# A change to a kernel

A Trainium2 kernel in raw Bass for eight cores. Each change is traced through the code before it is run; then its result is given, and at the end why.

## The inputs

From the reference program:

~~~python
kernel_name = 'mk_seq_postln_d1_jaxref_1024_f1c22a'
~~~

The reference program's inputs, by name, type and shape, before any split over the cores:

~~~text
L0_attn_src: float32 [2, 8192, 1024]
L0_attn_ln1_g: float32 [1024]
L0_attn_ln1_b: float32 [1024]
L0_attn_ln2_g: float32 [1024]
L0_attn_ln2_b: float32 [1024]
L0_attn_W1: float32 [1024, 4096]
L0_attn_b1: float32 [4096]
L0_attn_W2: float32 [4096, 1024]
L0_attn_b2: float32 [1024]
L0_ffn_Wg: float32 [8, 1024]
L0_ffn_bg: float32 [8]
L0_ffn_w1: float32 [8, 2048, 1024]
L0_ffn_w2: float32 [8, 1024, 1024]
~~~

## The kernel

This version passes the check below. Parts that the changes do not touch are left out, as marked.

~~~python
import numpy as np
import ml_dtypes
import concourse.bass as bass
import concourse.mybir as mybir
from concourse.bass_utils import run_bass_kernel_spmd
F32 = mybir.dt.float32
BF16 = mybir.dt.bfloat16
I32 = mybir.dt.int32
U32 = mybir.dt.uint32
AF = mybir.ActivationFunctionType
ALU = mybir.AluOpType
AX = mybir.AxisListType
NCORES = 8
T = 2048
HALO = 256
TH = T + 2 * HALO
D = 1024
DC = 8
H = 16
S = 8192
DFF = 4096
NHC = DFF // 128
NT = T // 128
NKT = TH // 128
NB = NT // 2
E = 8
MDFF = 2048
LN_EPS = 1e-5
CAP = 640
CT = CAP // 128
CH = CAP // 2
NSLOT = E * CAP
ROW = 1088
BIG = 4096.0
W_CT = 512
W_F = 520
W_S = 528
W_T = 536
PRE = (1, 4)
NOS = 5
SBUF_BASE = 16512
SBUF_END = 229376 - 64
class Ctr:
    def __init__(self, nc, name):
        self.h = nc.alloc_semaphore(name)
        self.n = 0
    def inc(self, instr, k=1):
        instr.then_inc(self.h, k)
        self.n += k
        return (self.h, self.n)
    def now(self):
        return (self.h, self.n)
class Bump:
    def __init__(self, lo, hi):
        self.at, self.hi = lo, hi
    def take(self, nbytes):
        o = (self.at + 31) // 32 * 32
        self.at = o + nbytes
        assert self.at <= self.hi, (self.at, self.hi)
        return o
class Builder:
    def __init__(self):
        nc = self.nc = bass.Bass("TRN2", target_bir_lowering=False)
        assert nc.sbuf_base <= SBUF_BASE, nc.sbuf_base
        self.te, self.ve, self.se, self.sy, self.ge = nc.tensor, nc.vector, nc.scalar, nc.sync, nc.gpsimd
# ... lines 66 to 75 left out
    def wait(self, eng, *toks):
        for tok in toks:
            if tok is None:
                continue
            h, n = tok
            key = (eng.engine, id(h))
            if self.seen.get(key, 0) >= n:
                continue
            self.seen[key] = n
            eng.wait_ge(h, n)
    def dram(self):
        nc = self.nc
        def ext(name, shape, dt=F32):
            return nc.dram_tensor(name, shape, dt, kind="ExternalInput").ap()
# ... lines 90 to 100 left out
        self.d_sut = ext("sut", [128, 128], BF16)
        self.d_vones = ext("vones", [128, NKT], BF16)
        self.d_misc = ext("misc", [128, 48])
        self.d_out = nc.dram_tensor("out", [T, D], F32, kind="ExternalOutput").ap()
        self.d_y = nc.dram_tensor("y_d", [T, D], F32, kind="Internal").ap()
        self.d_acc = nc.dram_tensor("acc_d", [T, D], F32, kind="Internal").ap()
        self.d_pw1 = nc.dram_tensor("pw1_d", [len(PRE), 128, DC, MDFF], BF16, kind="Internal").ap()
        self.d_pw2 = nc.dram_tensor("pw2_d", [len(PRE), 128, DC, D], BF16, kind="Internal").ap()
        self.d_xg = nc.dram_tensor("xg_d", [NSLOT, ROW // 2], I32, kind="Internal").ap()
    def sbuf(self):
        nc = self.nc
        def at(name, shape, dt, off):
            return nc.alloc_sbuf_tensor_at(name, shape, dt, offset=off).ap()
        cb = Bump(SBUF_BASE, SBUF_BASE + 4352)
        def con(name, shape, dt):
            n = int(np.prod(shape[1:])) * (2 if dt == BF16 else 4)
            return at(name, shape, dt, cb.take(n))
        self.IDENT = con("ident_s", [128, 128], BF16)
        self.TRI = con("tri_s", [128, 2, 128], BF16)
        self.SUT = con("sut_s", [128, 128], BF16)
        self.ONESB = con("onesb_s", [128, 128], BF16)
        self.WG = con("wg_s", [128, DC, E], F32)
        self.WGC = con("wgc_s", [128, DC, 2 * E], BF16)
        self.BG = con("bg_s", [128, E], F32)
        self.B1T = con("b1t_s", [128, NHC], F32)
        self.MISC = con("misc_s", [128, 48], F32)
        self.VONES = con("vones_s", [128, NKT], BF16)
        self.CTALL = con("ctall_s", [128, NT, E], F32)
        self.NEGM = con("negm_s", [128, 1], F32)
        self.MROW = con("mrow_s", [128, 1], F32)
        self.MH = con("mh_s", [128, 1], F32)
        self.CZ = con("cz_s", [128, 1], F32)
        self.CO = con("co_s", [128, 1], F32)
        nc.const_aps.register(F32, 0.0, self.CZ)
        nc.const_aps.register(F32, 1.0, self.CO)
        self.BASEC = con("basec_s", [128, E], F32)
        self.FLAG = con("flag_s", [128, 1], I32)
        self.ST = [con(f"st{k}_s", [128, 12], F32) for k in range(4)]
        self.MV = [con(f"mv{k}_s", [128, 2], F32) for k in range(4)]
        self.VE = [con(f"vee{k}_s", [128, 1], F32) for k in range(4)]
        self.RS = [con(f"rs{k}_s", [128, 1], F32) for k in range(4)]
        self.RD = [con(f"rd{k}_s", [128, 6], F32) for k in range(2)]
        g = self.G = {}
        g["l1"] = con("g_l1", [128, E], F32)
        g["lg"] = con("g_lg", [128, E], F32)
        g["srt"] = con("g_srt", [128, E], F32)
        g["ix"] = con("g_ix", [128, E], U32)
        g["ixf"] = con("g_ixf", [128, 2], F32)
        g["mm"] = con("g_mm", [128, 2], F32)
        g["oh"] = con("g_oh", [128, 2, E], F32)
        g["ohm"] = con("g_ohm", [128, 2, E], F32)
        g["ind"] = con("g_ind", [128, E], BF16)
        g["df"] = con("g_df", [128, 1], F32)
        g["ex"] = con("g_ex", [128, 1], F32)
        g["w"] = con("g_w", [128, 2], F32)
        g["ow"] = con("g_ow", [128, 2, E], F32)
        g["sl"] = con("g_sl", [128, E], F32)
        g["so"] = con("g_so", [128, 2, E], F32)
        g["sf"] = con("g_sf", [128, 2], F32)
        self.SI = [con(f"si{k}_s", [128, 2], I32) for k in range(2)]
        W1O = SBUF_BASE + 4352
        W2O = W1O + 65536
        RO = W2O + 65536
        self.W1 = at("w1_s", [128, DC, DFF], BF16, W1O)
        self.W2 = at("w2_s", [128, NHC, D], BF16, W2O)
        nb = Bump(RO, SBUF_END)
        u01 = nb.take(2 * 4096)
        g1o = nb.take(4096)
        b1o = nb.take(4096)
        self.G1 = at("g1_s", [128, D], F32, g1o)
        self.B1 = at("b1_s", [128, D], F32, b1o)
        self.UBF = at("ubf", [128, D], BF16, nb.take(2048))
        RA = nb.at
        a = Bump(RA, SBUF_END)
        self.SRCB = at("srcb", [128, 7, DC, 128], BF16, a.take(7 * 2048))
        self.VTOK = at("vtok", [128, 7, 8, 130], BF16, a.take(7 * 2080))
        sfo = a.take(7 * 4096)
        self.SF = at("sf", [128, 7, D], F32, sfo)
        x = Bump(W2O + 49152, W2O + 65536)
        self.ES = at("es", [128, 4, 1280], BF16, x.take(4 * 2560))
        self.TMP = at("tmpa", [128, 2, 384], F32, x.take(2 * 1536))
        self.ONESF = at("onesf_s", [1, 128], F32, x.take(512))
        self.IDENTF = at("identf_s", [128, 128], F32, x.take(512))
        b = Bump(RA, SBUF_END)
        self.HQ = at("hq", [128, NHC, 256], BF16, b.take(16384))
        u3 = b.take(4096)
        self.B2F = at("b2f_s", [3, D], F32, u3)
        self.HII = [at(f"hi{k}", [128, ROW // 2], I32, b.take(ROW * 2)) for k in range(2)]
        self.HI = [x.bitcast(BF16) for x in self.HII]
        self.LO = at("lo", [128, D], BF16, b.take(2048))
        self.G2 = at("g2_s", [128, D], F32, b.take(4096))
        self.B2L = at("b2l_s", [128, D], F32, b.take(4096))
        self.SB = [at(f"sb{k}", [128, D], F32, b.take(4096)) for k in range(2)]
        assert u3 + 4096 + 2 * 2176 + 2048 <= sfo and b.at <= sfo + 4 * 4096
        b.at = sfo + 4 * 4096
        self.UT = at("ut", [128, DC, 256], BF16, b.take(4096))
        u2 = b.take(4096)
        self.U = [at("u0", [128, D], F32, u01), at("u1", [128, D], F32, u01 + 4096),
                  at("u2", [128, D], F32, u2), at("u3", [128, D], F32, u3)]
        hto = b.take(2048)
        self.HT = at("ht", [128, DC, 128], BF16, hto)
        self.UBF1 = at("ubf1", [128, D], BF16, hto)
        self.B2R = at("b2r_s", [3, D], BF16, b.take(2048))
        assert b.at == sfo + 7 * 4096
        self.W1E = [at(f"w1e{k}", [128, DC, MDFF], BF16, W1O + 32768 * k) for k in range(2)]
        self.W2E = [at(f"w2e{k}", [128, DC, D], BF16, W2O + 16384 * k) for k in range(2)]
        w = Bump(W2O + 32768, W2O + 65536)
        self.XT = [at(f"xt{k}", [128, DC, CAP], BF16, w.take(DC * CAP * 2)) for k in range(2)]
        self.AB = at("ab", [128, DC, CAP], BF16, w.take(DC * CAP * 2))
        c = Bump(RO, SBUF_END)
        self.XGI = [at(f"xgs{k}", [128, CT, ROW // 2], I32, c.take(CT * ROW * 2)) for k in range(2)]
        self.GA = [at(f"ga{k}", [128, D], F32, c.take(4096)) for k in range(8)]
        self.OS = [at(f"os{k}", [128, D], F32, c.take(4096)) for k in range(NOS)]
        self.SG = [at(f"sg{k}", [128, CAP], BF16, x.take(CAP * 2)) for k, x in enumerate((w, c))]
        self.XGS = [x.bitcast(BF16) for x in self.XGI]
        self.XGF = [x.bitcast(F32) for x in self.XGI]
        f = Bump(RO, SBUF_END)
        self.FX = at("fx", [128, 4, D], BF16, f.take(8192))
        self.FY = at("fy", [128, 4, D], F32, f.take(16384))
        self.FXT = at("fxt", [128, DC, 512], BF16, f.take(8192))
# ... lines 221 to 223 left out
        self.PS = nc.alloc_psum_tensor("ps", [128, 8, 512], F32).ap()
# ... lines 225 to 227 left out
        self.sT, self.sV, self.sS, self.sP = (Ctr(nc, "s_" + x) for x in "tvsp")
# ... lines 229 to 252 left out
    def preload_set(self, name):
        from concourse.hw_specs import get_activation_tables
        names = list(get_activation_tables(self.nc.m.arch).keys())
        self.se.add_instruction(mybir.InstLoadActFuncSet(
            name=self.nc.get_next_instruction_name(), act_func_set_id=names.index(name),
            ins=[], outs=[]))
    def stats(self, k, src):
        ve, sV = self.ve, self.sV
        ve.bn_stats(self.ST[k][:, 0:6], src[:, 0:512])
        self.wait(ve, sV.inc(ve.bn_stats(self.ST[k][:, 6:12], src[:, 512:1024])))
        self.wait(ve, sV.inc(ve.bn_aggr(self.MV[k], self.ST[k])))
        return sV.inc(ve.tensor_scalar_add(self.VE[k], self.MV[k][:, 1:2], LN_EPS))
    def rstd(self, k, v_ve):
        self.wait(self.ge, v_ve)
        return self.sP.inc(self.ge.tensor_tensor(self.RS[k], self.VE[k], self.MH, ALU.pow))
    def key_blocks(self, kts, hp, n, bank, col):
        mm = None
        for x, kt in enumerate(kts):
            for j in range(n):
                c = col + 128 * (n * x + j)
                mm = self.te.matmul(self.PSB[:, bank, c:c + 128], self.VTOK[:, kt % 7, hp + j, 1:129], self.IDENT,
                                    is_transpose=True, start=True, stop=True)
        return self.sT.inc(mm)
    def key_copy(self, eng, ctr, kts, hp, n, bank, col, *toks):
        self.wait(eng, *toks)
        k = len(kts)
        dst = self.SRCB[:, kts[0] % 7:kts[0] % 7 + k, hp:hp + n, :]
        src = self.PSB[:, bank, col:col + 128 * n * k].rearrange("p (k c n) -> p k c n", k=k, c=n)
        return ctr.inc(eng.tensor_copy(dst, src) if eng is self.ve else eng.copy(dst, src))
    def load_sf(self, kt, *free):
        sy = self.sy
        self.wait(sy, *free)
        self.sf_tok[kt] = self.cSF[kt % 7].inc(
            sy.dma_start(out=self.SF[:, kt % 7], in_=self.d_srcP[128 * kt:128 * kt + 128, :]), 16)
    def build_v(self, kt, *free):
        ge, sl = self.ge, kt % 7
        self.wait(ge, *free)
        self.wait(ge, self.sf_tok[kt], self.v_const)
        ge.tensor_copy(self.VTOK[:, sl, :, 0:130:129], self.VONES[:, kt:kt + 1].unsqueeze(1).broadcast_to([128, 8, 2]))
        self.vt_tok[kt] = self.sP.inc(ge.tensor_copy(
            self.VTOK[:, sl, :, 1:129], self.SF[:, kt % 7].rearrange("p (c n) -> p c n", c=8)))
    def load_w(self, i):
        if i < 8:
            r = self.d_w1.rearrange("(c p) n -> p c n", p=128)
            self.w1_tok = self.cW1.inc(self.ge.dma_start(out=self.W1[:, i, :], in_=r[:, i, :]), 16)
        else:
            j = 4 * (i - 8)
            r = self.d_w2.rearrange("(c p) n -> p c n", p=128)
            g = max(0, i - 13)
            self.w2_tok[g] = self.cW2[g].inc(self.ge.dma_start(out=self.W2[:, j:j + 4, :], in_=r[:, j:j + 4, :]), 16)
    def prologue(self):
        te, ve, se, sy, ge = self.te, self.ve, self.se, self.sy, self.ge
        self.k_tok, self.sf_tok, self.vt_tok, self.w2_tok = {}, {}, {}, {}
        rows = self.d_srcP[0:640, :].rearrange("(k p) n -> p k n", p=128)
        PARTS = ((0, 2), (2, 4), (4, 8))
        def load_part(x):
            lo, hi = (128 * h for h in PARTS[x])
            return self.cF[x].inc(sy.dma_start(out=self.SF[:, 0:5, lo:hi], in_=rows[:, :, lo:hi]), 16)
        d_f = [load_part(0)]
        v_ident = self.cI.inc(sy.dma_start(out=self.IDENT, in_=self.d_ident), 16)
# ... lines 313 to 315 left out
        d_f.append(load_part(2))
        for kt in range(5):
            self.sf_tok[kt] = d_f[2]
        for kt in (5, 6):
            self.load_sf(kt)
        def cast(eng, ctr, x, k0, k1):
            h0, h1 = PARTS[x]
            self.wait(eng, d_f[x])
            return ctr.inc(eng.tensor_copy(
                self.VTOK[:, k0:k1, h0:h1, 1:129],
                self.SF[:, k0:k1, 128 * h0:128 * h1].rearrange("p k (c n) -> p k c n", n=128)))
        ve.memset(self.ONESF, 1.0)
        ve.memset(self.ONESB, 1.0)
# ... lines 329 to 338 left out
        p_one = self.sP.inc(ge.tensor_copy(self.VTOK[:, 0:5, :, 0:130:129],
                                           self.VONES[:, 0:5].unsqueeze(2).unsqueeze(3).broadcast_to([128, 5, 8, 2])))
        self.va_tok = (v_a, p_one)
        for kt in range(5):
            self.vt_tok[kt] = cast(ge, self.sP, 2, kt, kt + 1)
        for kt in (7, 8):
            self.load_sf(kt, v_a, self.vt_tok[kt - 7])
        self.build_v(5)
        self.wait(te, v_a, v_ident)
        t0 = self.key_blocks((0, 1, 2), 0, 2, 0, 0)
        self.wait(te, p_a)
        t1 = self.key_blocks((3, 4), 0, 2, 1, 0)
        k_a = (self.key_copy(se, self.sS, (0, 1, 2), 0, 2, 0, 0, t0), self.key_copy(ve, self.sV, (3, 4), 0, 2, 1, 0, t1))
        self.wait(te, *k_a)
        t = self.sT.inc(te.matmul(self.PS[:, 5, :], self.SRCB[0:64, 2, 0, :], self.SRCB[0:64, 0:4, 0, :],
                                  start=True, stop=True))
        self.wait(te, p_b)
        t0 = self.key_blocks((0, 1, 2), 2, 2, 6, 0)
        t1 = self.key_blocks((3, 4), 2, 2, 7, 0)
        self.wait(ve, t)
        v_m = self.sV.inc(ve.tensor_reduce(self.MROW, self.PS[:, 5, :], AX.X, ALU.max))
        self.k_b = (self.key_copy(se, self.sS, (0, 1, 2), 2, 2, 6, 0, t0),
                    self.key_copy(ve, self.sV, (3, 4), 2, 2, 7, 0, t1))
        def offset():
            self.wait(te, v_m, v_id)
            t = self.sT.inc(te.matmul(self.PS[0:1, 5, 0:128], self.MROW, self.IDENTF, is_transpose=True,
                                      start=True, stop=True))
            self.wait(ve, t)
            v = self.sV.inc(ve.tensor_reduce(self.MROW[0:1, :], self.PS[0:1, 5, 0:128], AX.X, ALU.max))
            self.wait(te, v)
            t = self.sT.inc(te.matmul(self.PS[:, 5, 0:1], self.ONESF, self.MROW[0:1, :], start=True, stop=True))
            self.wait(ve, t)
            return self.sV.inc(ve.tensor_scalar(self.NEGM, self.PS[:, 5, 0:1], -1.0, 24.0, ALU.mult, ALU.add))
        self.offset = offset
    def attention(self):
        te, ve, se, sy, ge = self.te, self.ve, self.se, self.sy, self.ge
        sT, sV, sS, sP = self.sT, self.sV, self.sS, self.sP
        PS, ES = self.PS, self.ES
        NU = NT * 8
        t_qk, t_pv, s_ex, v_mk, v_ev, t_kb, v_kc = {}, {}, {}, {}, {}, {}, {}
        self.wait(ve, self.v_const)
        tri = self.TRI.unsqueeze(1).broadcast_to([128, 2, 2, 128])
        def qk(n):
            i, hp = divmod(n, 8)
            b0 = 3 * (n % 2)
            if i == 0 and hp in (2, 4):
                self.wait(te, *(self.k_b if hp == 2 else self.k_c))
            if i > 0:
                self.wait(te, self.k_tok[i + 4, hp])
            if n >= 2:
                self.wait(te, s_ex[n - 2], v_kc.get(n - 2))
            kt = i + 5
            nk = (0 if hp < 4 else 2) if i == 0 else 1
            if kt < NKT and nk:
                self.wait(te, self.vt_tok[kt])
                t_kb[n] = nk, self.key_blocks((kt,), 2 * hp - 8 if i == 0 else hp, nk, b0 + 1, 256)
            mm = t_e4 = None
            for j, hf in ((4, 0), (1, 1), (0, 0), (2, 1), (1, 0), (3, 1), (2, 0), (4, 1), (3, 0), (0, 1)):
                col = 896 * hf + 128 * j
                if (j, hf) == (0, 1):
                    self.wait(te, t_e4)
                mm = te.matmul(PS[:, b0 + col // 512, col % 512:col % 512 + 128],
                               self.SRCB[64 * hf:64 * hf + 64, (i + j) % 7, hp, :],
                               self.SRCB[64 * hf:64 * hf + 64, (i + 2) % 7, hp, :],
                               start=True, stop=True)
                if t_e4 is None:
                    t_e4 = sT.inc(mm)
            t_qk[n] = sT.inc(mm)
        def ex(n):
            b0 = 3 * (n % 2)
            self.wait(se, t_qk[n])
            if n >= 4:
                self.wait(se, t_pv[n - 4])
            src = bass.AP(PS.tensor, PS.offset + 512 * b0, [[4096, 128], [896, 2], [1, 640]])
            s_ex[n] = sS.inc(se.activation(ES[:, n % 4, :].rearrange("p (h k) -> p h k", h=2), src, AF.Exp,
                                           bias=self.NEGM))
        def second_half(x):
            kts = ((0, 1), (2, 3), (4,))[x]
            self.wait(te, self.vt_tok[4], *(self.k_b if x == 0 else self.k_c))
            t = self.key_blocks(kts, 4, 4, 7, 0)
            self.k_c = (self.key_copy(ve, sV, kts, 4, 4, 7, 0, t),)
        def key_part(n):
            if n in t_kb:
                i, hp = divmod(n, 8)
                nk, tok = t_kb[n]
                h0 = 2 * hp - 8 if i == 0 else hp
                v_kc[n] = self.key_copy(ve, sV, (i + 5,), h0, nk, 3 * (n % 2) + 1, 256, tok, s_ex[n])
                for h in range(h0, h0 + nk):
                    self.k_tok[i + 5, h] = v_kc[n]
        def mask(n):
            self.wait(ve, s_ex[n])
            e = bass.AP(ES.tensor, ES.offset + (n % 4) * 1280, [[5120, 128], [640, 2], [512, 2], [1, 128]])
            v_mk[n] = sV.inc(ve.tensor_mul(e, e, tri))
        def group(n):
            i, hp = divmod(n, 8)
            return 3 * i + hp // 3
        def pv(n):
            i, hp = divmod(n, 8)
            g = group(n)
            bank = 6 + g % 2
            if i == 0 and hp == 0:
                self.wait(te, *self.va_tok, *self.k_b)
            if i > 0 or hp == 4:
                self.wait(te, self.vt_tok[i + 4])
            if hp % 3 == 0 and g >= 2:
                self.wait(te, v_ev[g - 2])
            if g == 1:
                self.wait(te, *self.k_c)
            self.wait(te, v_mk[n])
            mm = None
            for hf in range(2):
                c0 = 130 * (hp % 3) + 65 * hf
                for j in range(5):
                    mm = te.matmul(PS[:, bank, c0:c0 + 65],
                                   ES[:, n % 4, 640 * hf + 128 * j:640 * hf + 128 * j + 128],
                                   self.VTOK[:, (i + j) % 7, hp, 65 * hf:65 * hf + 65],
                                   start=(j == 0), stop=(j == 4))
            t_pv[n] = sT.inc(mm)
        def load_consts():
            for out, in_ in ((self.SUT, self.d_sut), (self.B1T, self.d_b1T), (self.MISC, self.d_misc),
                             (self.WG, self.d_wgT.rearrange("(c p) e -> p c e", p=128)),
                             (self.BG, self.d_bg.broadcast_to([128, E]))):
                self.c2_tok = self.cG1.inc(sy.dma_start(out=out, in_=in_), 16)
            self.cG1.inc(sy.dma_start(out=self.G1, in_=self.d_rows[0:1, :].broadcast_to([128, D])), 16)
            self.g1_tok = self.cG1.inc(sy.dma_start(out=self.B1, in_=self.d_rows[1:2, :].broadcast_to([128, D])), 16)
        def evict(n):
            i, hp = divmod(n, 8)
            if hp not in (2, 5, 7):
                return
            g = group(n)
            bank, k = 6 + g % 2, g % 2
            h0 = 6 * (hp // 3)
            nh = 6 if hp != 7 else 4
            base, pairs = PS.offset + 512 * bank, nh // 2
            sums = bass.AP(PS.tensor, base, [[4096, 128], [130, pairs], [129, 2]])
            vals = bass.AP(PS.tensor, base + 1, [[4096, 128], [130, pairs], [64, 2], [1, 64]])
            rd = self.RD[k][:, 0:nh].rearrange("p (c h) -> p c h", h=2)
            self.wait(ve, t_pv[n])
            self.wait(ve, sV.inc(ve.reciprocal(rd, sums)))
            tmp = self.TMP[:, k, 0:64 * nh].rearrange("p (c h d) -> p c h d", h=2, d=64)
            v_ev[g] = sV.inc(ve.tensor_mul(tmp, vals, rd.unsqueeze(3).broadcast_to([128, pairs, 2, 64])))
            self.wait(ve, v_ev[g], self.sf_tok[i + 2], self.vt_tok[i + 2])
            y = self.SF[:, (i + 2) % 7, 64 * h0:64 * (h0 + nh)]
            v = sV.inc(ve.tensor_add(y, y, self.TMP[:, k, 0:64 * nh]))
            if hp == 7:
                self.wait(sy, v)
                self.ys_tok[i] = self.cYS[i % 3].inc(
                    sy.dma_start(out=self.d_y[128 * i:128 * i + 128, :], in_=self.SF[:, (i + 2) % 7]), 16)
                if i == 0:
                    load_consts()
                if i >= 1 and i + 8 < NKT:
                    self.load_sf(i + 8, self.ys_tok[i - 1])
                if i in (3, 4):
                    self.load_u(i - 3)
                if i == 13:
                    self.load_u(2, self.vt_tok[NKT - 1])
        self.ys_tok = {}
        self.u_tok, self.p_r1, self.v_u, self.s_ub, self.t_ut, self.s_ut = {}, {}, {}, {}, {}, {}
        self.x_bank3 = None
        prep = {}
        for t in (0, 1):
            for x, go in enumerate(self.prep_steps(t)):
                prep[NU - 44 + 16 * t + 3 * x] = go
        for n in range(NU + 3):
            if n in (2, 3, 4):
                second_half(n - 2)
            if n < NU:
                if n != 1:
                    qk(n)
                if n == 0:
                    v_negm = self.offset()
                    self.wait(te, v_negm)
                    self.wait(se, v_negm)
                    qk(1)
                ex(n)
            if 0 <= n - 1 < NU:
                key_part(n - 1)
                mask(n - 1)
            if 0 <= n - 2 < NU:
                pv(n - 2)
            if 0 <= n - 3 < NU:
                evict(n - 3)
            if n in prep:
                prep[n]()
            if n % 8 == 2 and n < NU and n // 8 + 6 < NKT:
                i = n // 8
                self.build_v(i + 6, t_pv[8 * i - 1] if i >= 1 else None)
            if n % 8 == 3 and n // 8 < 14:
                self.load_w(n // 8)
            if n == NU - 10:
                self.prep_cast(0, ge, sP)
            if n == NU - 4:
                self.prep_cast(1, ge, sP, self.ys_tok[11])
            if n == NU:
                self.wait(te, s_ex[NU - 2])
                for t in (0, 1):
                    self.prep_ut(t, self.vt_tok[NKT - 1], bank=2 - t)
        self.t_attn = t_pv[NU - 1]
        self.s_attn = s_ex[NU - 1]
        self.v_attn = sV.now()
    def load_u(self, t, *free):
        sy = self.sy
        self.wait(sy, self.ys_tok[t], *free)
        self.u_tok[t] = self.cU[t % 4].inc(sy.dma_start(out=self.U[t % 4], in_=self.d_y[128 * t:128 * t + 128, :]), 16)
    def load_sb(self, t, *free):
        sy = self.sy
        self.wait(sy, *free)
        self.sbl_tok[t] = self.cSB[t % 2].inc(
            sy.dma_start(out=self.SB[t % 2], in_=self.d_srcP[HALO + 128 * t:HALO + 128 * t + 128, :]), 16)
    def add_sb(self, t):
        ve = self.ve
        self.wait(ve, self.sbl_tok[t], self.g2_tok)
        self.v_sba[t] = self.sV.inc(ve.tensor_add(self.SB[t % 2], self.SB[t % 2], self.B2L))
    def prep_steps(self, t):
        ve, sV = self.ve, self.sV
        k, u = t % 2, self.U[t % 4]
        def half(x):
            self.wait(ve, self.u_tok[t])
            self.v_bs = sV.inc(ve.bn_stats(self.ST[k][:, 6 * x:6 * x + 6], u[:, 512 * x:512 * x + 512]))
        def moments():
            self.wait(ve, self.v_bs)
            self.wait(ve, sV.inc(ve.bn_aggr(self.MV[k], self.ST[k])))
            self.p_r1[t] = self.rstd(k, sV.inc(ve.tensor_scalar_add(self.VE[k], self.MV[k][:, 1:2], LN_EPS)))
        def centre():
            self.wait(ve, self.g1_tok)
            self.v_c1 = sV.inc(ve.scalar_tensor_tensor(u, u, self.MV[k][:, 0:1], self.G1, ALU.subtract, ALU.mult))
        def scale():
            self.wait(ve, self.v_c1, self.p_r1[t])
            self.v_u[t] = sV.inc(ve.scalar_tensor_tensor(u, u, self.RS[k], self.B1, ALU.mult, ALU.add))
        return [lambda: half(0), lambda: half(1), moments, centre, scale]
    def prep(self, t):
        for go in self.prep_steps(t):
            go()
    def prep_cast(self, t, eng=None, ctr=None, *free):
        eng, ctr = eng or self.se, ctr or self.sS
        self.wait(eng, self.v_u[t], self.t_ut.get(t - 1), self.vt_tok[NKT - 1], *free)
        dst, src = self.UBF1 if t == 1 else self.UBF, self.U[t % 4]
        self.s_ub[t] = ctr.inc(eng.copy(dst, src) if eng is self.se else eng.tensor_copy(dst, src))
    def transpose8(self, src, *toks, bank=3):
        te = self.te
        self.wait(te, *toks)
        if bank == 3:
            self.wait(te, self.x_bank3)
        mm = None
        for dc in range(DC):
            mm = te.matmul(self.PSB[:, bank, 128 * dc:128 * dc + 128], src[:, 128 * dc:128 * dc + 128], self.IDENT,
                           is_transpose=True, start=True, stop=True)
        return self.sT.inc(mm)
    def prep_ut(self, t, *free, bank=3):
        se = self.se
        self.t_ut[t] = self.transpose8(self.UBF1 if t == 1 else self.UBF, self.s_ub[t], bank=bank)
        self.wait(se, self.t_ut[t], *free)
        c = 128 * (t % 2)
        self.s_ut[t] = self.sS.inc(
            se.copy(self.UT[:, :, c:c + 128], self.PSB[:, bank, :].rearrange("p (c n) -> p c n", c=DC)))
        if bank == 3:
            self.x_bank3 = self.s_ut[t]
    def post(self, t):
        ve, se, sy, sV = self.ve, self.se, self.sy, self.sV
# ... lines 598 to 614 left out
    def hi_cast(self, t):
        se = self.se
        self.wait(se, self.v_x1[t], self.sc_tok.get(t - 2), self.xi_tok if t % 2 else None)
        self.s_hi[t] = self.sS.inc(se.copy(self.HI[t % 2][:, 0:D], self.U[t % 4]))
    def low(self, t):
        ve = self.ve
        self.wait(ve, self.s_hi[t], self.t_lo.get(t - 1))
        self.v_lo[t] = self.sV.inc(ve.tensor_sub(self.LO, self.U[t % 4], self.HI[t % 2][:, 0:D]))
    def gate_hi(self, t):
        se = self.se
        tok = self.transpose8(self.HI[t % 2], self.s_hi[t])
        self.wait(se, tok, self.t_glo.get(t - 1))
        self.x_bank3 = self.s_ht[t] = self.sS.inc(
            se.copy(self.HT, self.PSB[:, 3, :].rearrange("p (c n) -> p c n", c=DC)))
    def gate_lo(self, t):
        te, se = self.te, self.se
        self.wait(te, self.s_ht[t], self.v_cum.get(t - 1))
        mm = None
        for dc in range(DC):
            mm = te.matmul(self.PS[:, 2, 0:16], self.HT[:, dc, :], self.WGC[:, dc, :], start=(dc == 0), stop=False)
        t_h = self.sT.inc(mm)
        self.t_lo[t] = tok = self.transpose8(self.LO, self.v_lo[t])
        self.wait(se, tok, t_h)
        self.x_bank3 = self.s_lt[t] = self.sS.inc(
            se.copy(self.HT, self.PSB[:, 3, :].rearrange("p (c n) -> p c n", c=DC)))
    def gate_mm(self, t):
        te, ve, se, sV = self.te, self.ve, self.se, self.sV
# ... lines 642 to 655 left out
        self.wait(se, v_df)
        s_ex = self.sS.inc(se.activation(g["ex"], g["df"], AF.Exp))
        w(ve.max_index(g["ix"], g["srt"], g["lg"]))
        w(ve.tensor_copy(g["ixf"], g["ix"][:, 0:2]))
# ... lines 660 to 665 left out
        hif = hii.bitcast(F32)
        self.wait(ve, self.sc_tok.get(t - 2), self.xi_tok if t % 2 else self.v_hi0)
        sV.inc(ve.tensor_scalar(hii[:, W_F:W_F + 16].rearrange("p (a e) -> p a e", a=2), g["ohm"],
                                self.MISC[:, 32 + t:33 + t], BIG, ALU.mult, ALU.add))
        sV.inc(ve.tensor_scalar(hii[:, W_T:W_T + 1], self.MISC[:, 32 + t:33 + t], BIG, None, ALU.add))
        self.wait(ve, s_ex)
        w(ve.tensor_scalar_add(g["df"], g["ex"], 1.0))
        w(ve.reciprocal(g["w"][:, 0:1], g["df"]))
# ... lines 674 to 679 left out
        te, ve, ge, sV = self.te, self.ve, self.ge, self.sV
# ... lines 681 to 698 left out
    def ffn(self):
        te, ve, se, sy, ge = self.te, self.ve, self.se, self.sy, self.ge
        sT, sV, sS = self.sT, self.sV, self.sS
# ... lines 702 to 731 left out
        for k in range(3):
            self.wait(ve, sV.inc(ve.tensor_copy(lo, self.B2F)))
            m = self.MISC[0:3, 16 + k:17 + k]
            if k == 0:
                sV.inc(ve.tensor_scalar(self.B2R, lo, m, None, ALU.mult))
            else:
                sV.inc(ve.scalar_tensor_tensor(self.B2R, lo, m, self.B2R, ALU.mult, ALU.add))
            self.wait(ve, sV.inc(ve.tensor_sub(self.B2F, self.B2F, lo)))
        v_b2 = sV.now()
        self.load_u(3, v_b2)
        def clear_lists():
            self.wait(se, v_in)
            self.xi_tok = self.cXI.inc(se.dma_start(
                out=self.d_xg.rearrange("(t p) c -> p t c", p=128),
                in_=self.HII[1].unsqueeze(1).broadcast_to([128, NSLOT // 128, ROW // 2])), 16)
# ... lines 747 to 749 left out
        for b in range(NB):
# ... lines 751 to 755 left out
            for hc in range(NHC):
                n = b * NHC + hc
                bank = n % 2
                if n >= 2:
                    self.wait(te, s_h[n - 2])
                mm = None
                for dc in range(DC):
                    mm = te.matmul(self.PS[:, bank, 0:256], self.W1[:, dc, 128 * hc:128 * hc + 128], self.UT[:, dc, :],
                                   start=(dc == 0), stop=(dc == DC - 1))
                t1 = sT.inc(mm)
                self.wait(se, t1)
                s_h[n] = sS.inc(se.activation(self.HQ[:, hc, :], self.PS[:, bank, 0:256], AF.Relu,
                                              bias=self.B1T[:, hc:hc + 1]))
                self.t_f1end = t1
                if b == 0 and hc == 26:
                    clear_lists()
                if b > 0:
# ... lines 773 to 796 left out
                    if hc == 26:
                        for go in precast[2 * b - 2:2 * b]:
                            go()
                    if more and hc == 2:
                        self.load_u(na, self.ac_tok[pa], self.s_hi[pa], self.v_lo[pa])
                    if more and hc == 15:
                        self.load_u(nb, self.ac_tok[pb], self.s_hi[pb], self.v_lo[pb])
                if more and hc == 22:
                    self.prep(na)
            self.wait(te, self.w2_tok[0], v_b2, self.v_attn)
            if not more:
                self.early_expert_loads()
            for k, t in enumerate((ta, tb)):
                if t >= 2:
                    self.wait(te, self.v_f2[t - 2])
                if k == 1:
# ... lines 813 to 815 left out
                    self.post(ta)
                for hf in range(2):
                    te.matmul(self.PS[:, 4 + 2 * k + hf, :], self.ONESB[0:3, :], self.B2R[:, 512 * hf:512 * hf + 512],
                              start=True, stop=False)
                mm = None
                for hc in range(NHC):
                    self.wait(te, s_h[b * NHC + hc], self.w2_tok[max(0, hc // 4 - 5)])
                    for hf in range(2):
                        mm = te.matmul(self.PS[:, 4 + 2 * k + hf, :], self.HQ[:, hc, 128 * k:128 * k + 128],
                                       self.W2[:, hc, 512 * hf:512 * hf + 512], start=False, stop=(hc == NHC - 1))
                    if more and k == 0:
                        if hc == 2:
                            self.prep_cast(na)
# ... lines 829 to 835 left out
                    if k == 1:
                        if hc == 22:
                            self.hi_cast(ta)
                            self.low(ta)
                        if not more and hc == 25:
                            self.gate_hi(ta)
                        if not more and hc == 28:
                            self.gate_lo(ta)
                self.t_f2[t] = sT.inc(mm)
# ... lines 845 to 855 left out
    def early_expert_loads(self):
        self.e1_tok, self.e2_tok = {}, {}
        for go in self.load_w1e(0, self.t_f1end):
            go()
    def precast_list(self):
        ge = self.ge
        def part(x, w, lo, hi):
            def go():
                src, dst = ((self.d_mw1, self.d_pw1), (self.d_mw2, self.d_pw2))[w]
                self.pw_tok[x] = self.cPW[x].inc(ge.dma_start(
                    out=dst[x][:, lo:hi, :],
                    in_=src[PRE[x]].rearrange("(c p) n -> p c n", p=128)[:, lo:hi, :]), 16)
            return go
        self.pw_tok = {}
        out = []
        for x in range(len(PRE)):
            out += [part(x, 0, 0, 4), part(x, 0, 4, 8), part(x, 1, 0, 8)]
        return out
    def moe_entry(self):
        nc = self.nc
        te, ve, se, sy, ge = self.te, self.ve, self.se, self.sy, self.ge
        sV = self.sV
# ... lines 878 to 883 left out
        for eng in (te, ve, se, sy, ge):
            self.wait(eng, v_fl)
        over = nc.values_load(self.FLAG[0:1, 0:1], min_val=0, max_val=1, skip_runtime_bounds_check_because="written as 0 or 1 by is_gt")
        with nc.If(over > 0):
            saved = dict(self.seen)
# ... lines 889 to 892 left out
    def load_w1e(self, e, *free):
        if e in PRE:
            self.wait(self.sy, self.pw_tok[PRE.index(e)], *free)
            self.e1_tok[e] = self.cE1[e % 2].inc(
                self.sy.dma_start(out=self.W1E[e % 2], in_=self.d_pw1[PRE.index(e)]), 16)
            return []
        def part(c):
            def go():
                self.wait(self.ge, *free)
                self.e1_tok[e] = self.cD1[e % 2].inc(self.ge.dma_start(
                    out=self.W1E[e % 2][:, c:c + 2, :],
                    in_=self.d_mw1[e].rearrange("(c p) n -> p c n", p=128)[:, c:c + 2, :]), 16)
            return go
        return [part(c) for c in (0, 2, 4, 6)]
    def load_w2e(self, e, *free):
        if e in PRE:
            self.wait(self.sy, self.pw_tok[PRE.index(e)], *free)
            self.e2_tok[e] = self.cE2[e % 2].inc(
                self.sy.dma_start(out=self.W2E[e % 2], in_=self.d_pw2[PRE.index(e)]), 16)
            return
        self.wait(self.ge, *free)
        self.e2_tok[e] = self.cD2[e % 2].inc(self.ge.dma_start(
            out=self.W2E[e % 2], in_=self.d_mw2[e].rearrange("(c p) n -> p c n", p=128)), 16)
    def sparse(self):
        te, ve, se, sy, ge = self.te, self.ve, self.se, self.sy, self.ge
        sT, sV, sS, sP = self.sT, self.sV, self.sS, self.sP
        PS, PSB = self.PS, self.PSB
# ... lines 920 to 923 left out
        def load_xg(e, *free):
            self.wait(sy, *free)
            xg_tok[e] = self.cXG[e % 2].inc(sy.dma_start(
                out=self.XGI[e % 2],
                in_=self.d_xg[CAP * e:CAP * e + CAP, :].rearrange("(t p) c -> p t c", p=128)), 16)
# ... lines 929 to 941 left out
        def transposes(e, t):
            nonlocal nb
            r = nb % 2
            nb += 1
            bank = 4 + 2 * r
            self.wait(te, xg_tok[e], *ring_b[r])
            if e == 0 and t == 0:
                self.wait(te, *end_b)
            if t == 0 and e >= 2:
                self.wait(te, t_w1[e - 2])
            mm = None
            for dc in range(DC):
                mm = te.matmul(PSB[:, bank, 128 * dc:128 * dc + 128], self.XGS[e % 2][:, t, 128 * dc:128 * dc + 128],
                               self.IDENT, is_transpose=True, start=True, stop=True)
            t_xt[e, t] = sT.inc(mm)
            xt, src = self.XT[e % 2][:, :, 128 * t:128 * t + 128], PSB[:, bank, :].rearrange("p (c n) -> p c n", c=DC)
            if e == 0 and t % 2:
                self.wait(ve, t_xt[e, t])
                s_xt[e, t] = sV.inc(ve.tensor_copy(xt, src))
            else:
                self.wait(se, t_xt[e, t])
                s_xt[e, t] = sS.inc(se.copy(xt, src))
# ... lines 964 to 969 left out
        for e in range(E):
            k = e % 2
            for t in range(CT):
# ... lines 973 to 977 left out
                if gi >= 8:
                    self.wait(ge, gs_tok[gi - 8], v_o.get(gi - 8))
                ga_tok[gi] = self.cGA[sl].inc(ge.indirect_dma_start(
                    out=self.GA[sl], out_offset=None, in_=self.d_acc,
                    in_offset=bass.IndirectOffsetOnAxis(ap=self.XGI[k][:, t, W_T:W_T + 1], axis=0),
                    bounds_check=self.r_tok, oob_is_err=False), 16)
            if e >= 1 and e + 1 < E and e + 1 not in PRE:
                self.load_w2e(e + 1, t_w2[e - 1, CT - 1])
            self.wait(te, self.e1_tok[e], *(s_xt[e, t] for t in range(CT)))
            for j in range(DC):
# ... lines 988 to 1011 left out
                self.wait(ve, s_sg[n], tu)
                if j == 0 and e >= 1:
                    self.wait(ve, t_w2[e - 1, CT - 1])
                v_a[n] = sV.inc(ve.tensor_mul(self.AB[:, j, :].rearrange("p (x n) -> p x n", x=2),
# ... lines 1016 to 1018 left out
            t_w1[e] = sT.now()
            parts = self.load_w1e(e + 2, t_w1[e]) if e + 2 < E else []
            self.wait(te, self.e2_tok[e])
            for t in range(CT):
# ... lines 1023 to 1029 left out
                for f in range(DC):
                    self.wait(te, v_a[DC * e + f])
                    for hf in range(2):
                        mm = te.matmul(PS[:, ba + hf, :], self.AB[:, f, 128 * t:128 * t + 128],
                                       self.W2E[k][:, f, 512 * hf:512 * hf + 512], start=(f == 0), stop=(f == DC - 1))
                t_w2[e, t] = sT.inc(mm)
                if e + 1 < E:
# ... lines 1037 to 1049 left out
                if e > 0:
                    q = gi % 4
                    p_r = self.rstd(q, self.stats(q, ga))
                    def finish(gi=gi, sl=sl, q=q, p_r=p_r, k=k, t=t, e=e):
                        o = gi % NOS
                        self.wait(ve, p_r, os_tok.get(gi - NOS))
                        v_o[gi] = sV.inc(ve.tensor_scalar(self.OS[o], self.GA[sl], self.MV[q][:, 0:1], self.RS[q],
                                                          ALU.subtract, ALU.mult))
                        self.wait(ge, v_o[gi])
                        os_tok[gi] = self.cOS[o].inc(ge.indirect_dma_start(
                            out=self.d_out, out_offset=bass.IndirectOffsetOnAxis(ap=self.XGI[k][:, t, W_S + e:W_S + e + 1], axis=0),
                            in_=self.OS[o], in_offset=None, bounds_check=self.r_tok, oob_is_err=False), 16)
# ... lines 1062 to 1068 left out
            if e + 2 < E:
                if e + 2 in PRE:
                    self.load_w2e(e + 2, t_w2[e, CT - 1])
                load_xg(e + 2, t_xt[e, CT - 1], v_y[CT * e + CT - 1],
                        *(gs_tok[CT * e + t] for t in range(CT)), *(os_tok.get(CT * e + t) for t in range(CT)))
        for c in self.cOS:
            self.wait(ge, c.now())
        for c in self.cGS:
            self.wait(ge, c.now())
    def dense(self):
        nc = self.nc
        te, ve, se, sy, ge = self.te, self.ve, self.se, self.sy, self.ge
        fT, fV, fS, fP = (Ctr(nc, "f_" + x) for x in "tvsp")
        fD, fO = Ctr(nc, "f_d"), Ctr(nc, "f_o")
        PS, PSB = self.PS, self.PSB
# ... lines 1084 to 1091 left out
        for c in range(4):
# ... lines 1093 to 1109 left out
            for e in range(E):
# ... lines 1111 to 1131 left out
                for t in range(4):
                    if t:
                        self.wait(te, fV.now())
                    mm = None
                    for hf in range(2):
                        for f in range(DC):
                            mm = te.matmul(PS[:, 2 + hf, :], self.FA[:, f, 128 * t:128 * t + 128],
# ... lines 1139 to 1158 left out
_NC_CACHE = {}
def get_nc():
    if "nc" not in _NC_CACHE:
        _NC_CACHE["nc"] = Builder().nc
    return _NC_CACHE["nc"]
def make_inputs(core, X):
# ... lines 1165 to 1176 left out
    misc[:, 0:16] = np.tile(np.arange(8), 2)[None, :]
# ... lines 1178 to 1198 left out
def kernel(**inputs):
    nc = get_nc()
    in_maps = [make_inputs(c, inputs) for c in range(NCORES)]
    res = run_bass_kernel_spmd(nc, in_maps, core_ids=list(range(NCORES)))
    out = np.empty((2, S, D), np.float32)
    for c in range(NCORES):
        b, t0 = c // 4, 2048 * (c % 4)
        out[b, t0:t0 + T] = np.asarray(res.results[c]["out"])
    return out
~~~

## The check

Each version is built for the chip and then run in the instruction-level simulator with its race detector on. The run must end, and the outputs must be finite and agree with the reference within bounds. A version can fail by a data race, a semaphore race, a deadlock, NaN or inf, wrong values, a read of memory that it has not written, or a refusal by the build. The simulator fills memory that was never written with NaN and refuses most reads of bytes that still belong to an earlier tile.

## Change 1, to the kernel above

~~~diff
--- before.py
+++ after.py
@@ -422,7 +422,7 @@
                 i, hp = divmod(n, 8)
                 nk, tok = t_kb[n]
                 h0 = 2 * hp - 8 if i == 0 else hp
-                v_kc[n] = self.key_copy(ve, sV, (i + 5,), h0, nk, 3 * (n % 2) + 1, 256, tok, s_ex[n])
+                v_kc[n] = self.key_copy(ve, sV, (i + 5,), h0, nk, 3 * (n % 2) + 1, 256, tok)
                 for h in range(h0, h0 + nk):
                     self.k_tok[i + 5, h] = v_kc[n]
         def mask(n):
~~~

### Trace

1. The diff has one hunk, in `key_part`. The call `self.key_copy(ve, sV, (i + 5,), h0, nk, 3 * (n % 2) + 1, 256, tok, s_ex[n])` loses its last token. It touches one VectorE copy per work item holding key blocks: source PSUM bank `3*(n%2)+1`, destination SRCB slot `(i+5)%7`, increment on sV. Shapes, banks and counts are unchanged; only a wait on sS disappears.

2. Which bytes does the copy read? `key_blocks((kt,), ..., nk, b0 + 1, 256)` writes bf16 columns 256 to 255+128*nk, and the copy reads the same range. In fp32 columns of the bank this is 128 to 191 for nk=1 and 128 to 255 for nk=2. The first item with blocks is n=4 (i=0, hp=4): nk = 2, kt = 5, b0 = 0, bank 1, fp32 columns 128..255.

3. Who else uses bank 1 for n=4? In `qk` the score column is `col = 896 * hf + 128 * j`. Pair (4,0) gives col 512, which is bank b0+1 columns 0..127. Pair (0,1) gives col 896, bank b0+1 columns 384..511. All other pairs land in b0 or b0+2. `ex` reads `[[4096, 128], [896, 2], [1, 640]]` from 512*b0: columns 0..639 and 896..1535, hence the same two pieces of bank b0+1. The bytes are disjoint from the copy's, but bank and all four quadrants are shared.

4. Does byte disjointness close it? The Trainium skill's PSUM page says a VectorE access and a ScalarE or TensorE access to one bank and quadrant at once raises PSUM_COLLISION, reads against reads and disjoint columns included, with no hardware arbitration. Thus an order between these engines is needed by bank, and byte layout does not supply it.

5. What does the remaining token order? `t_kb[n]` is the sT value incremented on the last `key_blocks` transpose. The ten score matmuls come after it in `qk`, with `t_e4` on (4,0) and `t_qk[n]` on (0,1), both higher sT values. So `tok` orders the copy after the transposes alone. Neither the (4,0) and (0,1) writes nor the activation, which waits on `t_qk[n]`, is before the copy by that token.

6. Could an earlier VectorE wait cover it through `seen` or queue order? In iteration n=5 the calls are `qk(5)`, `ex(5)`, `key_part(4)`, `mask(4)`. The preceding VectorE work is iteration 4's `mask(3)`, which waits `s_ex[3]`; `evict(1)` returns because hp=1 is not in (2, 5, 7). `mask(4)` does wait `s_ex[4]`, but it follows the copy. The last sS value VectorE has seen is therefore that of `ex(3)`, below `s_ex[4]`.

7. Could ordering come from the other side? `ex(4)` waits `t_qk[4]` and `t_pv[0]`; neither depends on the copy of n=4. The consumer `qk(n+2)` waits `s_ex[n], v_kc.get(n - 2 + 2)` in effect, meaning item n's copy, which protects the next reuse of the bank only. So ACT and VectorE on bank 1 are mutually unordered.

8. A likely schedule: `ex(3)` ends; `ex(4)` may start over 1280 elements while VectorE does `mask(3)` (512 elements), then the copy of 256 bf16 elements from bank 1. The copy can fall inside `ex(4)`.

9. A middle item: n=12 (i=1, hp=4), nk=1, b0=0, bank 1, kt=6. VectorE precedes it with `mask(11)`, again only `s_ex[11]`. The last items with blocks are at i=10 (kt=15) if TH=2560 gives NKT=20, so actually i up to 14 (kt=19): n=119, b0=3, bank 4. The same gap repeats.

10. Does the destination add a fault? SRCB slot `(i+5)%7` held tile i-2, last read by the score matmuls of item 8(i-2)+hp. MATMULs complete in program order, and the transposes behind `tok` come later, so that write-after-read is closed. Later readers wait `self.k_tok[i + 4, hp]`, still set from `v_kc`. Values therefore stay correct as far as bytes go.

11. Deadlock: removing a wait adds no cycle, and sV still gets one increment per copy, so counts hold. No operand or allocation changes, so the build has nothing new to refuse.

12. Weighing: the sole fault is bank b0+1 accessed by VectorE's copy unordered with PE's score writes and ACT's Exp read, first at n=4. It is present regardless of timing as an ordering gap, and the check counts bank conflicts as data races. The forecast is a data race.

Verdict before the run: it fails with a data race (chance of passing: 5 in 100).

### Result

The version failed with a data race.

~~~text
PsumBankConflict: PSUM bank conflict (core 0): DVE READ(ps) and the earlier PE WRITE(ps) both use PSUM bank 1, partitions 0-31, and nothing orders them: the earlier instruction is PE instruction #106 and engine DVE is only synchronized with PE instructions through #105.
Prior Instruction I-367 :  PE Matmult out=[dt.float32@ps_set+512:[[4096, 128], [1, 128]]] in=[dt.bfloat16@srcb_106_set+2560:[[7168, 64], [1, 128]], dt.bfloat16@srcb_106_set+4608:[[7168, 64], [1, 128]]] start_tensor_calc=True stop_tensor_calc=True tile_size=(64, 128) tile_position=(0, 0)  update:S[s_t]++1
Current Instruction I-409 : DVE TensorCopy out=[dt.bfloat16@srcb_106_set+5120:[[7168, 128], [1, 256]]] in=[dt.bfloat16@ps_set+1280:[[8192, 128], [1, 256]]]  update:S[s_v]++1
~~~

## Trying a fix

Step 5 found this: I-409 is the n=4 copy, I-367 the (4, 0) score write in bank 1, and #105 the last transpose that `tok` counts. The copy needs order against PE and ACT; finishing it before the scores supplies both and keeps `s_ex[n]` out.

~~~diff
--- before.py
+++ after.py
@@ -393,4 +393,6 @@
                 self.wait(te, self.vt_tok[kt])
                 t_kb[n] = nk, self.key_blocks((kt,), 2 * hp - 8 if i == 0 else hp, nk, b0 + 1, 256)
+                key_part(n)
+                self.wait(te, v_kc[n])
             mm = t_e4 = None
             for j, hf in ((4, 0), (1, 1), (0, 0), (2, 1), (1, 0), (3, 1), (2, 0), (4, 1), (3, 0), (0, 1)):
@@ -513,5 +515,4 @@
                 ex(n)
             if 0 <= n - 1 < NU:
-                key_part(n - 1)
                 mask(n - 1)
             if 0 <= n - 2 < NU:
~~~

The copy is issued after its transposes, and TensorE waits for it before the first score. `ex(n)` waits `t_qk[n]`, so ACT follows too. The copy still omits `s_ex[n]`. It now precedes `mask(n-1)`, so sV numbers shift, but tokens are recorded at emission. Each new wait names an instruction emitted earlier, which excludes a cycle. The SRCB slot's old reader stays ahead of the transposes. A hidden dependence in left-out lines is the small remaining risk. Chance of passing: 93 in 100.

The patched version passed the check.

The patched version passed, though it was not run on a chip. It cures the fault: the copy still omits `s_ex[n]`, and both PE and ACT now follow it. It gives up TensorE's chance to run scores beside the copy. All ten wait, though only pairs (4, 0) and (0, 1) use that bank. Moving (4, 0) next to (0, 1), with the wait in front of them, would be another place to mend, provided that `t_e4` is still taken on (4, 0) and not on whichever score comes first; no run tested that.

## Why change 1 failed

The deciding rule is the bank check, which agrees with the Trainium skill's PSUM page: different engines need an order per bank and quadrant, even for disjoint columns. In the passing kernel `s_ex[n]` supplied it, because `ex` waits `t_qk[n]`, the increment on the last of the ten scores.

A chip is exposed too: that page says colliding reads mostly return wrong data. No chip run shows the overlap.

The trace in hindsight. Step 5 decided it, with the place given by step 2. Step 6 holds: before the copy the latest sS count VectorE had waited for was that of `s_ex[3]`.

Step 9's "The last items with blocks are at i=10 (kt=15)" is false; with NKT = 2560/128 = 20 the last is i=14 (kt=19), as its own sentence then says, giving n=119 and bank 4.

The result settles the bank against the PE write. The overlap with `ex`'s read, named in steps 7 and 12, is not in the message, so the failing run does not show it. The patched version closes both: TensorE waits for the copy before the scores, and `ex` waits for the scores.

To carry over. When a wait is removed from a PSUM read, list every access by other engines to the same bank and quadrant, emitted before or after the read and including disjoint columns, and check that each is ordered before the read by a wait that remains, or is itself ordered after the read.
